# A change to a kernel

A Trainium2 kernel in raw Bass. Each change is traced through the code before it is run; then its result is given, and at the end why.

## The inputs

From the reference program:

~~~python
kernel_name = 'mk_macaron_d1_jaxref_r8_01b902'
~~~

The reference program's inputs, by name, type and shape:

~~~text
L0_attn_x: float32 [1, 1024, 256]
L0_attn_ln1_g: float32 [256]
L0_attn_ln1_b: float32 [256]
L0_attn_ln2_g: float32 [256]
L0_attn_ln2_b: float32 [256]
L0_attn_tm_g: float32 [256]
L0_attn_tm_b: float32 [256]
L0_attn_time_decay: float32 [256]
L0_attn_time_first: float32 [256]
L0_attn_Wk: float32 [256, 256]
L0_attn_Wv: float32 [256, 256]
L0_attn_Wr: float32 [256, 256]
L0_attn_Wo: float32 [256, 256]
L0_attn_bo: float32 [256]
L0_attn_cm_g: float32 [256]
L0_attn_cm_b: float32 [256]
L0_attn_Wck: float32 [256, 1024]
L0_attn_Wcv: float32 [1024, 256]
L0_attn_Wcr: float32 [256, 256]
L0_ffn_norm1_w: float32 [256]
L0_ffn_norm2_w: float32 [256]
L0_ffn_wq: float32 [256, 2048]
L0_ffn_wk: float32 [256, 512]
L0_ffn_wv: float32 [256, 512]
L0_ffn_wo: float32 [2048, 256]
L0_ffn_gate_w: float32 [256, 8]
L0_ffn_w1: float32 [8, 256, 512]
L0_ffn_w3: float32 [8, 256, 512]
L0_ffn_w2: float32 [8, 512, 256]
~~~

## The kernel

This version passes the check below. Parts that the changes do not touch are left out, as marked.

~~~python
from contextlib import ExitStack
import numpy as np
import concourse.bass as bass
from concourse import mybir
F32 = mybir.dt.float32
F32R = mybir.dt.float32r
BF16 = mybir.dt.bfloat16
F16 = mybir.dt.float16
I32 = mybir.dt.int32
U32 = mybir.dt.uint32
ALU = mybir.AluOpType
ACT = mybir.ActivationFunctionType
AX = mybir.AxisListType
P = 128
T, D = 1024, 256
NT, DC = T // P, D // P
HEADS, KVH, HD = 16, 4, 128
REP = HEADS // KVH
E, F = 8, 512
# ... lines 20 to 25 left out
SCALE = float(1.0 / np.sqrt(HD))
# ... lines 27 to 92 left out
        before = [(what, *blocks[n - 1][:2]) for what in ("project", "crossed", "straight", "rotated")] if n else [None] * 4
# ... lines 94 to 116 left out
    for step, before in later:
# ... lines 118 to 123 left out
        for step, (engine, us, at, before) in steps.items():
# ... lines 125 to 137 left out
        engine, us, _, _ = steps[step]
# ... lines 139 to 191 left out
C_KEY, C_THR, C_BEFORE, C_SLOT = 0, 8, 72, 136
C_TOKEN = C_SLOT + NS * E
C_CHOICE = C_TOKEN + NT
C_SPARE = C_CHOICE + TOPK * NT
# ... lines 196 to 198 left out
C_ALL = C_TILE + 24
CHOICES = TOPK * NT
def constants():
# ... lines 202 to 204 left out
    rope = np.concatenate([np.concatenate([cos, cos]), np.concatenate([-sin, sin])], axis=1)
# ... lines 206 to 208 left out
    before = (r[:, None] < r[None, :]).astype(np.float32) / P
    small = np.zeros((P, C_ALL), np.float32)
    e = np.arange(E)
    small[:, C_KEY:C_KEY + E] = E - e
    small[:, C_THR:C_THR + E * E] = np.tile(np.where(e == 0, -1, e), E)
    small[:, C_BEFORE:C_BEFORE + E * E] = (e[None, :] < e[:, None]).ravel()
    small[:, C_SLOT:C_TOKEN] = np.repeat(np.arange(NS), E)
    small[:, C_TOKEN:C_CHOICE] = r[:, None] + P * np.arange(NT)
    small[:, C_CHOICE:C_SPARE] = 1 + r[:, None] + P * np.arange(CHOICES)
    small[:, C_SPARE:C_PLACE] = T + r[:, None]
    small[:, C_PLACE:C_LEFT] = -r[None, :] / P
    small[:, C_TILE:C_TILE + NS] = ROUND + np.arange(NS)
    small[:, C_LEFT:C_TILE] = T - 1 - r[:, None] - P * np.arange(NT)
    return {
        "c_rope": np.ascontiguousarray(rope, np.float32),
        "c_square": np.ascontiguousarray(np.concatenate([ident, mask, before], axis=1)),
        "c_small": small,
    }
def macaron(nc, a, out, scratch):
    rows_dram, sum_dram = scratch
    sums = [sum_dram, out.rearrange("a t d -> (a t) d")]
    with ExitStack() as ctx:
        def sb(name, shape, dt=F32, c=ctx):
            return c.enter_context(nc.sbuf_tensor(name, shape, dt))
# ... lines 233 to 238 left out
            sb("x_place", [P, NT, D], c=phase)
            xs = sb("xs", [P, 2, D], c=phase)
            ys = sb("ys", [P, 2, D], c=phase)
            xsT = sb("xsT", [P, 2, 2, DC, P], F32R, c=phase)
            hid = sb("hid", [P, 2, F], c=phase)
            hidT = sb("hidT", [P, 2, F], c=phase)
        with ExitStack() as phase:
            sb("x_place_too", [P, 2 * NT, D], c=phase)
            cr_high = sb("cr_high", [P, DC, D], F32R, c=phase)
            u = sb("u", [P, D], c=phase)
            vmix = sb("vmix", [P, DC], c=phase)
            keep = sb("keep", [P, DC], c=phase)
            moment = sb("moment", [P, 4, NT, 2], c=phase)
            spreads = sb("spreads", [P, 4, 2, NT], c=phase)
            deviation = sb("deviation", [P, 4, 2, NT], c=phase)
            inverse_of = sb("inverse_of", [P, 4, 2, NT], c=phase)
            offset = sb("offset", [P, 4, NT], c=phase)
        with ExitStack() as phase:
            sb("x_and_hidden_place", [P, 3 * NT, D], c=phase)
            ck_high = sb("ck_high", [P, DC, RI], F32R, c=phase)
        probs = sb("probs", [P, 2, REP, T])
        flat = probs[:].rearrange("p a b t -> p (a b t)")
# ... lines 261 to 267 stand in the diff
        ones16 = sb("ones16", [P, P], BF16)
        ones16x4 = ones16[:].rearrange("p (o n) -> p o n", o=1).broadcast_to([P, 4, P])
        causal = sb("causal", [P, T], BF16)
        ones = sb("ones", [P, P])
        small = sb("small", [P, C_ALL])
        cols = sb("cols", [P, 2, 8])
        gate = sb("gate", [P, DC, E])
        place16 = sb("place16", [P, P], F16)
        stats = sb("stats", [P, NT, 6])
        meanvar = sb("meanvar", [P, NT, 2])
        mean = sb("mean", [P, NT])
        var = sb("var", [P, 2, NT])
        std = sb("std", [P, 2, NT])
        rstd = sb("rstd", [P, 2, NT])
# ... lines 282 to 287 stand in the diff
            values = sb("values", [P, 2, NT, KVH * HD], F32R, c=phase)
            queriesT = sb("queriesT", [P, 2, REP, T], F32R, c=phase)
            straight = sb("straight", [P, 2, HALF], c=phase)
            crossed = sb("crossed", [P, 2, HALF], c=phase)
            probsT = sb("probsT", [P, 3, 2, REP * P], F32R, c=phase)
            attnT = sb("attnT", [P, 2, 2, REP * P], F32R, c=phase)
            w_in = sb("w_in", [P, DC, REP * HD + HD], c=phase)
            with ExitStack() as routing_phase:
                hT = sb("hT", [P, NT, DC, P], c=routing_phase)
            w_qkv = sb("w_qkv", [P, 2, DC, REP * HD + HD], F32R, c=phase)
            wo_in = sb("wo_in", [P, REP, D], c=phase)
            w_o = [sb("w_o_even", [P, 2, REP, D], F32R, c=phase), None]
            with ExitStack() as opening_phase:
# ... lines 301 to 313 stand in the diff
            pick = sb("pick", [P, 2, NT, E], c=phase)
            both = sb("both", [P, NT, E], BF16, c=phase)
            top = sb("top", [P, 2, NT], c=phase)
            key = sb("key", [P, NT], c=phase)
            wts = sb("wts", [P, 2, NT], c=phase)
            cube = sb("cube", [P, NS, E], c=phase)
            tiles = sb("tiles", [P, E], c=phase)
            first = sb("first", [P, E], c=phase)
            slotf = sb("slotf", [P, CHOICES], c=phase)
            tilef = sb("tilef", [P, CHOICES], c=phase)
            placef = sb("placef", [P, CHOICES], c=phase)
            source = sb("source", [P, 3, NS], c=phase)
            token_of = sb("token_of", [P, NS], U32, c=phase)
            row_of = sb("row_of", [P, NS], U32, c=phase)
            ownerf = sb("ownerf", [P, NS], c=phase)
            owner = sb("owner", [P, NS], I32, c=phase)
            with ExitStack() as tiles_phase:
                parts13 = sb("parts13", [P, 2, 2, 2 * DC * F], F32R, c=tiles_phase)
                gated = sb("gated", [P, 2, F], c=tiles_phase)
                in_place = sb("in_place", [P, CHOICES, P], F16, c=tiles_phase)
                marks = sb("marks", [P, CHOICES, NS], F16, c=tiles_phase)
                in_tile = sb("in_tile", [P, CHOICES, NS], F16, c=tiles_phase)
# ... lines 336 to 367 left out
        S = {}
        for name in (
            "square_in consts_in x_in x_in_last cols_in qkv_in wo_in saved base_in spare_in halved halves_in added ids_ready "
# ... lines 371 to 374 left out
            "turn_done probsT_high probsT_low pv_done attnT_high attnT_low squared out_ps out_added "
# ... lines 376 to 389 left out
        sum_tiles = [dst[0:T].rearrange("(t p) d -> p t d", p=P) for dst in sums]
        rows_tiles = rows_dram.rearrange("(t p) d -> p t d", p=P)
        wq_d = a["L0_ffn_wq"].rearrange("(c p) (g n) -> p c g n", p=P, g=KVH)
        wk_d = a["L0_ffn_wk"].rearrange("(c p) (g n) -> p c g n", p=P, g=KVH)
        wv_d = a["L0_ffn_wv"].rearrange("(c p) n -> p c n", p=P)
        wo_d = a["L0_ffn_wo"].rearrange("(g r p) d -> p g r d", p=P, g=KVH)
# ... lines 396 to 399 left out
        def softmax_n(gg, i, hd):
            if gg % KVH == 0 and i < EARLY:
# ... lines 402 to 406 left out
        class Group:
            def __init__(self, f, g, order):
                self.gg = f * KVH + g
                self.users, self.last = slot_users(order)
                self.first = first = order is FIRST
                self.qk0 = 10 * KVH * f + (0 if first else len(_first) + 10 * g + (1 if g else 0))
# ... lines 413 to 420 left out
            def terms(self, block):
# ... lines 422 to 424 left out
                r = self.qk0 - len(_first) * (self.gg // KVH + 1) + n
# ... lines 426 to 437 left out
        def _(sp):
            sp.dma_start(x[:, 0:4, :], x_dram[:, 0:4, :]).then_inc(S["x_in"], 16)
            sp.dma_start(x[:, 4:NT, :], x_dram[:, 4:NT, :]).then_inc(S["x_in_last"], 16)
            def load_constants():
# ... lines 442 to 446 left out
                sp.dma_start(small[:], a["c_small"]).then_inc(S["consts_in"], 16)
# ... lines 448 to 452 left out
            def attention_weights(f):
                def load(g, first=False):
                    gg = f * KVH + g
                    sp.dma_start(w_in[:, :, 0:REP * HD], wq_d[:, :, bass.ds(g, 1), :]).then_inc(S["qkv_in"], 16)
                    sp.dma_start(w_in[:, :, REP * HD:], wk_d[:, :, bass.ds(g, 1), :]).then_inc(S["qkv_in"], 16)
# ... lines 458 to 463 left out
                    sp.dma_start(wo_in[:], wo_d[:, bass.ds(g, 1), :, :]).then_inc(S["wo_in"], 16)
                if f == 0:
                    load(0, True)
                    given = a["L0_attn_x"].rearrange("a t d -> (a t) d")
                    sp.dma_start(sum_dram[0:T], given).then_inc(S["base_in"], 16)
                    for dst in sums:
                        sp.dma_start(dst[T:T + P], given[0:P]).then_inc(S["spare_in"], 16)
                else:
# ... lines 472 to 474 left out
                    sp.dma_start(sum_tiles[1], x).then_inc(S["saved"], 16)
                for g in range(1, KVH):
                    sp.wait_ge(S["w_split"], 2 * (f * KVH + g))
                    sp.wait_ge(S["wo_split"], 2 * (f * KVH + g))
                    load(g)
            def mixing_weights():
                for n, name in enumerate(("ln1_g", "ln1_b", "ln2_g", "ln2_b", "bo", "time_decay")):
                    sp.wait_ge(S["ys_ready"], 7 + n)
                    sp.dma_start(rows[:, n, :], a["L0_attn_" + name].rearrange("(a d) -> a d", a=1)
                                 .broadcast_to([P, D])).then_inc(S["rows_in"], 16)
# ... lines 485 to 496 left out
            def moe(f):
                sp.wait_ge(S["projected_qk"], 10 * KVH * (f + 1))
                load_expert(0)
                sp.wait_ge(S["scores_ready"], SOFT * KVH * (f + 1))
                for e in (1, 5, 6, 7):
                    load_expert(e)
                sp.wait_ge(S["pv_done"], NT * KVH * (f + 1))
# ... lines 504 to 517 left out
            sp.wait_ge(S["saved"], 16)
            sp.wait_ge(S["spare_in"], 16 * 2)
            sp.wait_ge(S["halves_in"], 16 * NT * 2)
            sp.wait_ge(S["added"], 16 * NS * 2)
        @block.gpsimd
        def _(pool):
            def split(g_n, dst, src, arrived, need, signal):
                pool.wait_ge(S[arrived], need * (g_n + 1))
                one = ones[:, 0:1].rearrange("p (a b) -> p a b", a=1).broadcast_to([P, src.shape[1], src.shape[2]])
                pool.tensor_tensor(dst[:, 0], src, one, ALU.mult).then_inc(S[signal], 1)
                pool.wait_ge(S[signal], 2 * g_n + 1)
                pool.tensor_tensor(dst[:, 1], src, dst[:, 0].bitcast(F32), ALU.subtract).then_inc(S[signal], 1)
            def group(f, g, order):
                grp = Group(f, g, order)
                for what, i, k in order["Pool"]:
                    if what == "wo_split":
                        continue
                    if what == "w_split":
                        pool.wait_ge(S["projected_qk"], grp.qk_n(("q1", REP - 1)) + 1)
                        split(grp.gg + 1, w_qkv, w_in[:], "qkv_in", 32, "w_split")
# ... lines 538 to 543 left out
                            pool.wait_ge(S["qk_ready"], n)
                        pool.tensor_tensor(dst[:, 1], direct, dst[:, 0].bitcast(F32), ALU.subtract
                                           ).then_inc(S["qk_ready"], 1)
                        continue
                    pool.wait_ge(S["cross_ready"], n + 1)
                    if what == "times_sines":
                        pool.tensor_tensor(across, across, rope[:, 1, half * HALF:(half + 1) * HALF], ALU.mult
                                           ).then_inc(S["sines_in"], 1)
                        continue
                    r = n - len(_first) * (f + 1)
                    pool.tensor_tensor(across, across, rope[:, 1, half * HALF:(half + 1) * HALF], ALU.mult
                                       ).then_inc(S["rotated"], 1)
                    pool.wait_ge(S["rotated"], 3 * r + 1)
                    pool.wait_ge(S["straight_ready"], n + 1)
                    pool.tensor_tensor(dst[:, 0], direct, across, ALU.add).then_inc(S["rotated"], 1)
                    pool.wait_ge(S["rotated"], 3 * r + 2)
                    pool.tensor_tensor(direct, direct, across, ALU.add).then_inc(S["rotated"], 1)
                    pool.wait_ge(S["rotated"], 3 * r + 3)
                    pool.tensor_tensor(dst[:, 1], direct, dst[:, 0].bitcast(F32), ALU.subtract).then_inc(S["qk_ready"], 1)
                if order is SECOND or order is ORDERS[True]:
                    if g:
                        pool.wait_ge(S["out_ps"], 2 * NT * grp.gg)
# ... lines 566 to 571 stand in the diff
            def value_weights(f):
                pool.wait_ge(S["wv_high"], f + 1)
                pool.tensor_tensor(w_v[:, 1], wv_in[:], w_v[:, 0].bitcast(F32), ALU.subtract).then_inc(S["wv_low"], 1)
            def attention(f):
                if f == 0:
                    first_weights(f)
                value_weights(f)
                if f == 0:
                    pool.wait_ge(S["consts_in"], 16 * 3)
                group(f, 0, FIRST)
                if f == 0:
                    pool.wait_ge(S["qk_ready"], len(_first))
                    pool.wait_ge(S["consts_ready"], 1)
                    split(f * KVH, w_o[0], wo_in[:], "wo_in", 16, "wo_split")
                group(f, 0, SECOND)
# ... lines 587 to 592 stand in the diff
                    pool.wait_ge(S["xs_turned"], NS * f + tau - 1)
# ... lines 594 to 604 stand in the diff
                    pool.wait_ge(S["added"], 16 * (NS * f + tau))
                pool.indirect_dma_start(
# ... lines 607 to 626 stand in the diff
                        gather(f, tau + 2)
                    if tau == 1:
                        pool.wait_ge(S["halves_in"], 16 * NT * (f + 1))
                    if tau:
                        scatter(f, tau - 1)
                scatter(f, NS - 1)
            def rwkv():
                pool.wait_ge(S["kT_ready"], 2 * IC)
                first_weights(1)
                pool.wait_ge(S["wo_split"], 2 * KVH + 1)
                pool.tensor_tensor(w_o[0][:, 1], wo_in[:], w_o[0][:, 0].bitcast(F32), ALU.subtract).then_inc(S["wo_split"], 1)
            attention(0)
            moe(0)
            rwkv()
            attention(1)
            moe(1)
        @block.scalar
        def _(act):
            n_std = [0]
            def sqrt(k=1):
                n_std[0] += 1
                act.wait_ge(S["var_ready"], n_std[0])
                act.activation(std[:, 0:k, :], var[:, 0:k, :], ACT.Sqrt).then_inc(S["std_ready"], 1)
            def group(f, g, order):
                grp = Group(f, g, order)
                gg = grp.gg
                for what, i, k in order["ACT"]:
                    if what == "crossed":
                        n, (_, across), s = grp.qk_n((i, k)), grp.terms((i, k)), grp.slot(("project", i, k))
                        scale = SCALE if i in ("k", "kk") else 1.0
# ... lines 657 to 661 left out
                        act.activation(across[0:64, :], ps[64:128, 2 * s, :], ACT.Copy, scale=scale)
                        act.activation(across[64:128, :], ps[0:64, 2 * s, :], ACT.Copy, scale=scale
                                       ).then_inc(S["cross_ready"], 1)
                    if what == "qk_high":
                        (direct, _), (_, _, dst) = grp.terms((i, k)), qk_place(i, k)
                        act.wait_ge(S["qk_sum"], len(_first) * f + grp.qk[i, k] + 1)
                        act.activation(dst[:, 0], direct, ACT.Copy).then_inc(S["qk_high"], 1)
                    if what == "v_high":
                        act.wait_ge(S["v_done_ps"], NT * f + i + 1)
                        act.activation(values[:, 0, i, :], ps[:, grp.v_bank(i), :], ACT.Copy).then_inc(S["v_high"], 1)
                    if what == "exp":
# ... lines 673 to 676 left out
                        act.activation(probs[:, i % 2, k, 0:w],
                                       ps[:, 2 * slot_n:2 * slot_n + 2, :].rearrange("p b n -> p (b n)")[:, at:at + w], ACT.Exp,
                                       bias=negmax[:, m:m + 1], scale=-1.0, accum_out=rowsum[:, r:r + 1]).then_inc(S["exp_done"], 1)
                    if what == "high":
                        m = turns_before(i) + k
                        act.wait_ge(S["turn_done"], TURNS * gg + m + 1)
                        act.activation(probsT[:, m % 3, 0, :], ps[:, 4 + m % 2, :], ACT.Copy).then_inc(S["probsT_high"], 1)
                    if what == "attn_high":
                        act.wait_ge(S["pv_done"], NT * gg + i + 1)
                        act.activation(attnT[:, i % 2, 0, :], ps[:, 6 + i % 2, :], ACT.Copy).then_inc(S["attnT_high"], 1)
                    if what == "hT_out":
                        act.wait_ge(S["hT_done"], NT * f + i + 1)
                        act.activation(hT[:, i].rearrange("p c n -> p (c n)"), ps[:, i % 3, 0:D], ACT.Copy
                                       ).then_inc(S["hT_out"], 1)
            def first_weights(f):
                act.wait_ge(S["qkv_in"], 32 * (KVH * f + 1))
                act.activation(w_qkv[:, 0], w_in[:], ACT.Copy).then_inc(S["w_split"], 1)
            def value_weights(f):
                act.wait_ge(S["wv_in"], 16 * (f + 1))
                act.activation(w_v[:, 0], wv_in[:], ACT.Copy).then_inc(S["wv_high"], 1)
            def attention(f):
                for t in range(NT):
                    act.wait_ge(S["h_ready"], NT * f + t + 1)
                    act.activation(y[:, t, :], h[:, t, :], ACT.Copy, scale=rstd[:, 1, t:t + 1]).then_inc(S["y_ready"], 1)
                if f == 0:
                    act.wait_ge(S["cols_in"], 16 * 8)
                for half in range(2):
                    act.wait_ge(S["turned"], NT * TURN_OF[f] + 4 * half + 4)
                    for c in range(DC):
                        act.activation(tokT[:, 0, c, half * HALF:(half + 1) * HALF], ps[:, 4 + 2 * half + c, :], ACT.Copy,
                                       scale=cols[:, c, N1:N1 + 1]).then_inc(S["tokT_high"], 1)
                value_weights(f)
                if f:
                    act.wait_ge(S["saved"], 16)
                group(f, 0, FIRST)
                group(f, 0, SECOND)
                for g in range(1, KVH - 1):
                    group(f, g, ORDERS[True])
                group(f, KVH - 1, ORDERS[False])
            def split_up(f, tau, k, e):
# ... lines 717 to 720 left out
                act.activation(parts13[:, par, 0, block], experts[:, bass.ds(e, 1), block], ACT.Copy
                               ).then_inc(S["w13_high"], 1)
            def take_xs(f, tau):
                par = tau % 2
                act.wait_ge(S["xs_turned"], NS * f + tau + 1)
                for c in range(DC):
                    act.activation(xsT[:, par, 0, c, :], ps[:, 4 + par, c * P:(c + 1) * P], ACT.Copy,
                                   scale=cols[:, c, N2:N2 + 1]).then_inc(S["xsT_high"], 1)
# ... lines 729 to 731 left out
                act.activation(gated[:, par, :], ps[:, 2 * par, :], ACT.Silu).then_inc(S["silu_done"], 1)
            def take_hid(f, tau):
                act.wait_ge(S["hid_turned"], NS * f + tau + 1)
                act.activation(hidT[:, tau % 2, :], ps[:, 6, :], ACT.Copy).then_inc(S["hidT_ready"], 1)
            def take_ys(f, tau):
                par = tau % 2
                act.wait_ge(S["down_done"], NS * f + tau + 1)
                if tau >= 2:
                    act.wait_ge(S["added"], 16 * (NS * f + tau - 1))
                else:
                    act.wait_ge(S["slot_wts_ready"], f + 1)
                act.activation(ys[:, par, :], ps[:, 7, 0:D], ACT.Copy, scale=slot_wts[:, tau:tau + 1]).then_inc(S["ys_ready"], 1)
            def expert(f, tau):
                if tau < E:
                    act.wait_ge(expert_in[tau], 48 * (f + 1))
                return act.value_load(owner[0:1, tau:tau + 1], min_val=tau * P // T, max_val=min(tau, E - 1))
            def moe(f):
                sqrt()
                act.wait_ge(S["rstd_ready"], f + 1)
                for t in range(NT):
                    act.activation(rows_out[:, t, :], h[:, t, :], ACT.Copy, scale=rstd[:, 0, t:t + 1]).then_inc(S["rows_ready"], 1)
                for n in range(2):
# ... lines 754 to 761 stand in the diff
                act.wait_ge(S["gap_ready"], f + 1)
                act.activation(key[:], key[:], ACT.Exp).then_inc(S["gap_exp"], 1)
                act.wait_ge(S["owner_ready"], f + 1)
                e = expert(f, 1)
                split_up(f, 1, 0, e)
                take_xs(f, 0)
                split_up(f, 1, 1, e)
                take_xs(f, 1)
                for tau in range(NS):
                    silu(f, tau)
                    if f == 0 and tau == NS - 1:
                        split_cv(0)
                    if 0 < tau < NS - 1:
                        take_xs(f, tau + 1)
                    if tau + 2 < NS:
                        e = expert(f, tau + 2)
                        split_up(f, tau + 2, 0, e)
                    if tau == 0:
                        split_up(f, 2, 1, e)
                    take_hid(f, tau)
                    if tau:
                        take_ys(f, tau - 1)
                    if 0 < tau < NS - 2:
                        split_up(f, tau + 2, 1, e)
                    if f == 0 and tau == NS - 2:
                        for c in range(DC):
                            split_ck(c)
# ... lines 789 to 791 left out
            def split_ck(c):
                act.wait_ge(S["ck_in"], 16 * DC)
                act.activation(ck_high[:, c], Wck[:, c], ACT.Copy).then_inc(S["wk_high"], 1)
            def split_cv(n):
                half = slice(n * IC // 2, (n + 1) * IC // 2)
                act.wait_ge(S["cv_in"], 16 * 2)
                act.activation(cv_high[:, half], Wcv[:, half], ACT.Copy).then_inc(S["wk_high"], 1)
# ... lines 799 to 803 left out
            def normalised(level, t, dst, src):
                return act.activation(dst[:, t, :], src[:, t, :], ACT.Identity, scale=inverse_of[:, level, 0, t:t + 1],
# ... lines 806 to 818 left out
            def take(half):
                act.wait_ge(S["z_turned"], 1 + half)
                for c in range(DC):
                    act.activation(xT[:, c, 1 + half * HALF:1 + (half + 1) * HALF], ps[:, 4 + 2 * half + c, :], ACT.Identity,
                                   scale=cols[:, c, TMG:TMG + 1], bias=cols[:, c, TMB:TMB + 1]).then_inc(S["xT_taken"], 1)
            def mix_shifted(half):
# ... lines 825 to 827 left out
                act.activation(mixT[:, 0, place], xT[:, 0, place], ACT.Copy, scale=keep[:, 0:1]).then_inc(S["mix_half"], 1)
# ... lines 829 to 831 left out
            def high(half):
                for c in range(DC):
                    place = slice(1 + half * HALF, 1 + (half + 1) * HALF)
                    act.wait_ge(S["xT_done"], DC * half + c + 1)
                    act.activation(xT_high[:, c, place], xT[:, c, place], ACT.Copy).then_inc(S["xT_high"], 1)
            def squares(th):
                for ic in range(IC + 1):
# ... lines 839 to 844 left out
                    if ic:
# ... lines 846 to 849 left out
                        act.activation(kT_high[:, ic - 1, :], relu[:, n % 4, :], ACT.Copy).then_inc(S["kT_high"], 1)
# ... lines 851 to 857 left out
            def rwkv():
                act.wait_ge(S["small_in"], 16 * 4)
                act.activation(cr_high[:], Wcr[:], ACT.Copy).then_inc(S["wk_high"], 1)
                act.wait_ge(S["xT_edge"], 1)
                act.activation(xT_high[:, :, 0:1], xT[:, :, 0:1], ACT.Copy).then_inc(S["xT_high"], 1)
                act.wait_ge(S["rows_in"], 16 * 6)
                for t in range(NT):
                    act.activation(decT[:, t, :], rows[:, 5, :], ACT.Exp, scale=small[:, C_LEFT + t:C_LEFT + t + 1]
# ... lines 866 to 897 left out
                act.wait_ge(S["wo_in"], 16 * (KVH + 1))
                act.activation(w_o[0][:, 0], wo_in[:], ACT.Copy).then_inc(S["wo_split"], 1)
# ... lines 900 to 907 left out
        @block.vector
        def _(dve):
            steps = [0]
            def link(ins):
                steps[0] += 1
                ins.then_inc(S["dve_step"], 1)
                dve.wait_ge(S["dve_step"], steps[0])
            n_std = [0]
            n_turn = [0]
            def rstds(k=1):
                n_std[0] += 1
                dve.wait_ge(S["std_ready"], n_std[0])
                link(dve.reciprocal(rstd[:, 0:k, :], std[:, 0:k, :]))
            def aggregate():
                for t in range(NT):
                    last = dve.bn_aggr(meanvar[:, t, :], stats[:, t, :])
                link(last)
            def two_norms(eps1, eps2):
                link(dve.tensor_scalar(var[:, 0, :], meanvar[:, :, 1], eps1, None, ALU.add))
                link(dve.reciprocal(std[:, 0, :], var[:, 0, :]))
                link(dve.tensor_tensor(var[:, 1, :], meanvar[:, :, 1], std[:, 0, :], ALU.mult))
                dve.tensor_scalar(var[:, 1, :], var[:, 1, :], eps2, None, ALU.add).then_inc(S["var_ready"], 1)
# ... lines 930 to 935 stand in the diff
                    for t in range(NT):
                        dve.wait_ge(S["x_in" if t < 4 else "x_in_last"], 16)
                        last = dve.bn_stats(stats[:, t, :], x[:, t, :])
                    link(last)
                aggregate()
                two_norms(EPS, EPS)
                for t in range(NT):
                    dve.tensor_scalar(h[:, t, :], x[:, t, :], meanvar[:, t, 0:1], rstd[:, 0, t:t + 1],
                                      ALU.subtract, ALU.mult).then_inc(S["h_ready"], 1)
                if f == 0:
                    dve.wait_ge(S["square_in"], 16)
                    dve.tensor_copy(square16[:], square[:]).then_inc(S["consts_ready"], 1)
                    link(dve.tensor_copy(causal[:, T - P:T], square[:, 1, :]))
                    dve.wait_ge(S["cols_in"], 16 * 8)
                n_turn[0] += 1
                for half in range(2):
                    place = slice(half * HALF, (half + 1) * HALF)
                    for c in range(DC):
                        dve.wait_ge(S["tokT_high"], 4 * f + 2 * half + c + 1)
                        dve.scalar_tensor_tensor(
                            out=tokT[:, 1, c, place], in0=ps[:, 4 + 2 * half + c, :], scalar=cols[:, c, N1:N1 + 1],
# ... lines 957 to 962 stand in the diff
                group(f, 0, FIRST)
                group(f, 0, SECOND)
                for g in range(1, KVH - 1):
                    group(f, g, ORDERS[True])
                group(f, KVH - 1, ORDERS[False])
                dve.wait_ge(S["out_added"], REP * NT * KVH * (f + 1))
            def group(f, g, order):
                grp = Group(f, g, order)
                gg = grp.gg
                for what, i, k in order["DVE"]:
                    if what == "straight":
                        n, (direct, _), s = grp.qk_n((i, k)), grp.terms((i, k)), grp.slot(("project", i, k))
                        _, half, _ = qk_place(i, k)
                        dve.wait_ge(S["cross_ready"], n + 1)
                        if order is FIRST and grp.qk[i, k] >= 4:
                            dve.wait_ge(S["qk_ready"], n - 3)
                        dve.scalar_tensor_tensor(out=direct, in0=ps[:, 2 * s, :],
                                                 scalar=SCALE if i in ("k", "kk") else 1.0,
                                                 in1=rope[:, 0, half * HALF:(half + 1) * HALF],
                                                 op0=ALU.mult, op1=ALU.mult).then_inc(S["straight_ready"], 1)
                    if what == "qk_sum":
                        n, (direct, across) = grp.qk_n((i, k)), grp.terms((i, k))
# ... lines 985 to 997 left out
                    if what == "max":
# ... lines 999 to 1002 left out
                        dve.tensor_tensor_reduce(out=row, in0=row, in1=causal[:, T - w:T], scale=-1.0, scalar=LARGEST,
# ... lines 1004 to 1016 left out
                    if what == "added":
# ... lines 1018 to 1020 left out
                        for hd in (2 * k, 2 * k + 1):
                            if hd:
                                dve.wait_ge(S["out_added"], REP * (NT * gg + i) + hd)
                            dve.scalar_tensor_tensor(out=h[:, i % NT, :], in0=ps[:, out_bank(i, k, order), (hd % 2) * D:(hd % 2 + 1) * D],
                                                     scalar=rowinv[:, m + hd:m + hd + 1], in1=h[:, i % NT, :],
                                                     op0=ALU.mult, op1=ALU.add).then_inc(S["out_added"], 1)
                        if k == 1 and order is ORDERS[False] and i >= 0:
                            dve.wait_ge(S["out_added"], REP * (NT * gg + i + 1))
                            dve.scalar_tensor_tensor(out=w_in[:, 0, 0:D], in0=h[:, i, :], scalar=1.0 / D, in1=h[:, i, :],
                                                     op0=ALU.mult, op1=ALU.mult, accum_out=var[:, 1, i:i + 1]
                                                     ).then_inc(S["squared"], 1)
            def route(f):
                bc = lambda ap: ap.rearrange("p (t o) -> p t o", o=1).broadcast_to([P, NT, E])
                keys = small[:, C_KEY:C_KEY + E].rearrange("p (o e) -> p o e", o=1).broadcast_to([P, NT, E])
                dve.wait_ge(S["logits_ps"], f + 1)
                logits = ps[:, 3, 0:NT * E].rearrange("p (t e) -> p t e", t=NT)
                for k in range(TOPK):
                    src = logits if k == 0 else work[:]
                    if k == 1:
# ... lines 1040 to 1042 left out
                        link(dve.scalar_tensor_tensor(out=work[:], in0=pick[:, 0], scalar=-BIG, in1=logits,
                                                      op0=ALU.mult, op1=ALU.add))
                    link(dve.tensor_reduce(top[:, k, :], src, AX.X, ALU.max))
                    link(dve.tensor_tensor(pick[:, k], src, bc(top[:, k, :]), ALU.is_equal))
                    link(dve.tensor_tensor(pick[:, k], pick[:, k], keys, ALU.mult))
# ... lines 1048 to 1052 left out
                dve.tensor_tensor(key[:], key[:], rstd[:, 0, :], ALU.mult).then_inc(S["gap_ready"], 1)
                dve.wait_ge(S["routing_ps"], f + 1)
                sq = cube[:, 0:E, :]
                link(dve.tensor_tensor(sq, ps[:, 1, 128:128 + E].rearrange("p (e o) -> p e o", o=1).broadcast_to([P, E, E]),
                                       small[:, C_THR:C_THR + E * E].rearrange("p (e k) -> p e k", e=E), ALU.is_gt))
                link(dve.tensor_reduce(tiles[:], sq, AX.X, ALU.add))
                link(dve.tensor_tensor(sq, tiles[:].rearrange("p (o e) -> p o e", o=1).broadcast_to([P, E, E]),
                                       small[:, C_BEFORE:C_BEFORE + E * E].rearrange("p (e k) -> p e k", e=E), ALU.mult))
                link(dve.tensor_reduce(first[:], sq, AX.X, ALU.add))
                link(dve.tensor_tensor(work[:], ps[:, 1, 0:NT * E].rearrange("p (t e) -> p t e", t=NT),
                                       first[:].rearrange("p (o e) -> p o e", o=1).broadcast_to([P, NT, E]), ALU.add))
                link(dve.tensor_tensor(pick[:], pick[:], work[:].rearrange("p (o t) e -> p o t e", o=1)
                                       .broadcast_to([P, TOPK, NT, E]), ALU.mult))
                link(dve.tensor_reduce(slotf[:], pick[:].rearrange("p k t e -> p (k t) e"), AX.X, ALU.add))
                link(dve.tensor_scalar(tilef[:], slotf[:], (1.0 - P) / (2 * P), ROUND, ALU.add, ALU.add))
                dve.tensor_tensor(in_tile[:], small[:, C_TILE:C_TILE + NS].rearrange("p (o n) -> p o n", o=1).broadcast_to([P, CHOICES, NS]),
                                  tilef[:].rearrange("p (c o) -> p c o", o=1).broadcast_to([P, CHOICES, NS]), ALU.is_equal
# ... lines 1070 to 1073 left out
                dve.tensor_tensor(marks[:], in_tile[:], small[:, C_CHOICE:C_SPARE].rearrange("p (c o) -> p c o", o=1)
                                  .broadcast_to([P, CHOICES, NS]), ALU.mult).then_inc(S["marked"], 1)
# ... lines 1076 to 1081 left out
                dve.tensor_scalar(source[:, 1, :], found, T + 0.5, -float(T), ALU.is_ge, ALU.mult)
                link(dve.scalar_tensor_tensor(out=source[:, 2, :], in0=found, scalar=0.0, in1=small[:, C_SPARE:C_PLACE],
                                              op0=ALU.is_equal, op1=ALU.mult))
# ... lines 1085 to 1088 left out
                link(dve.tensor_tensor(cube[:], small[:, C_SLOT:C_TOKEN].rearrange("p (n e) -> p n e", n=NS),
                                       tiles[:].rearrange("p (o e) -> p o e", o=1).broadcast_to([P, NS, E]), ALU.is_ge))
# ... lines 1091 to 1095 left out
                link(dve.tensor_scalar(wts[:, 1, :], key[:], 1.0, 2.0 / WT, ALU.add, ALU.mult))
                link(dve.reciprocal(wts[:, 0, :], wts[:, 1, :]))
                link(dve.tensor_tensor(wts[:, 1, :], key[:], wts[:, 0, :], ALU.mult))
                both_wts = wts[:].rearrange("p k t -> p (k t)")
                link(dve.tensor_copy(wts16[:, 0, :], both_wts))
                link(dve.scalar_tensor_tensor(out=wts16[:, 1, :], in0=both_wts, scalar=1.0, in1=wts16[:, 0, :],
                                              op0=ALU.mult, op1=ALU.subtract))
                for part in range(2):
                    dve.tensor_tensor(wt_marks[:, part], in_tile[:], wts16[:, part, :].rearrange("p (c o) -> p c o", o=1)
                                      .broadcast_to([P, CHOICES, NS]), ALU.mult).then_inc(S["parts_ready"], 1)
            def slot_weights(f):
                dve.wait_ge(S["slot_wts_ps"], f + 1)
                dve.tensor_scalar(slot_wts[:, 0:NS], ps[:, 7, 256:256 + NS], 1.0 / WT, None, ALU.mult).then_inc(S["slot_wts_ready"], 1)
            def split_up(f, tau, k, e):
                par, block = tau % 2, slice(k * DC * F, (k + 1) * DC * F)
                dve.wait_ge(S["w13_high"], 2 * (NS * f + tau) + k + 1)
                dve.tensor_tensor(parts13[:, par, 1, block], experts[:, bass.ds(e, 1), block],
                                  parts13[:, par, 0, block].bitcast(F32), ALU.subtract).then_inc(S["w13_low"], 1)
            def take_xs(f, tau):
                par = tau % 2
                dve.wait_ge(S["xsT_high"], DC * (NS * f + tau + 1))
                for c in range(DC):
                    dve.scalar_tensor_tensor(
                        out=xsT[:, par, 1, c, :], in0=ps[:, 4 + par, c * P:(c + 1) * P], scalar=cols[:, c, N2:N2 + 1],
                        in1=xsT[:, par, 0, c, :].bitcast(F32), op0=ALU.mult, op1=ALU.subtract).then_inc(S["xsT_ready"], 1)
            def gate_hid(f, tau):
                par = tau % 2
                dve.wait_ge(S["silu_done"], NS * f + tau + 1)
                dve.tensor_tensor(hid[:, par, :], gated[:, par, :], ps[:, 2 * par + 1, :], ALU.mult).then_inc(S["hid_ready"], 1)
            def expert(f, tau):
                if tau < E:
                    dve.wait_ge(expert_in[tau], 48 * (f + 1))
                return dve.value_load(owner[0:1, tau:tau + 1], min_val=tau * P // T, max_val=min(tau, E - 1))
            def moe(f):
                dve.wait_ge(S["squared"], NT * (f + 1))
# ... lines 1131 to 1137 stand in the diff
                split_up(f, 1, 0, e)
                take_xs(f, 0)
                split_up(f, 1, 1, e)
                take_xs(f, 1)
                for tau in range(NS):
                    gate_hid(f, tau)
                    if 0 < tau < NS - 1:
                        take_xs(f, tau + 1)
                    if tau == 0:
                        slot_weights(f)
                    if tau + 2 < NS:
                        e = expert(f, tau + 2)
                        for k in range(2):
                            split_up(f, tau + 2, k, e)
            def mark(ins):
                steps[0] += 1
                ins.then_inc(S["dve_step"], 1)
                return steps[0]
            def moments(level, src, tiles):
                for t in tiles:
                    last = dve.bn_stats(stats[:, t, :], src[:, t, :])
                link(last)
# ... lines 1160 to 1162 left out
            def spread(level, half):
# ... lines 1164 to 1166 left out
                if level == OUTER:
                    dve.tensor_scalar(spreads[:, level, 1, cols4], spread_of, 1.0 + EPS_RWKV, EPS * EPS_RWKV, ALU.mult, ALU.add)
# ... lines 1169 to 1175 left out
            def shift(level, half):
                cols4 = slice(4 * half, 4 * half + 4)
                dve.scalar_tensor_tensor(out=offset[:, level, cols4], in0=moment[:, level, cols4, 0], scalar=-1.0,
                                         in1=inverse_of[:, level, 0, cols4], op0=ALU.mult, op1=ALU.mult
                                         ).then_inc(S["shift_ready"], 1)
            def centred(level, src, gain, tiles):
                for t in tiles:
                    last = dve.scalar_tensor_tensor(out=y[:, t, :], in0=src[:, t, :], scalar=moment[:, level, t, 0:1],
                                                    in1=rows[:, gain, :], op0=ALU.subtract, op1=ALU.mult)
                return mark(last)
            def affine(level, k, bias, half):
                tiles = range(4 * half, 4 * half + 4)
                for t in tiles:
                    last = dve.scalar_tensor_tensor(out=y[:, t, :], in0=y[:, t, :], scalar=inverse_of[:, level, k, t:t + 1],
                                                    in1=rows[:, bias, :], op0=ALU.mult, op1=ALU.add)
# ... lines 1191 to 1193 left out
            def mix(half):
                place, next_place = slice(half * HALF, (half + 1) * HALF), slice(1 + half * HALF, 1 + (half + 1) * HALF)
                for c in (1, 0):
# ... lines 1197 to 1199 left out
                    else:
                        link(dve.tensor_scalar(mixT[:, c, place], xT[:, c, place], keep[:, c:c + 1], None, ALU.mult))
                    last = dve.scalar_tensor_tensor(out=mixT[:, c, place], in0=xT[:, c, next_place], scalar=cols[:, c, TF:TF + 1],
                                                    in1=mixT[:, c, place], op0=ALU.mult, op1=ALU.add)
# ... lines 1204 to 1220 left out
            def low(half):
                place = slice(1 + half * HALF, 1 + (half + 1) * HALF)
                dve.wait_ge(S["z_turned"], 3 + half)
                for c in range(DC):
                    dve.tensor_scalar(xT[:, c, place], ps[:, 4 - 2 * half + c, :], cols[:, c, CMG:CMG + 1], cols[:, c, CMB:CMB + 1],
                                      ALU.mult, ALU.add).then_inc(S["xT_done"], 1)
# ... lines 1227 to 1230 left out
            def squares(th):
                for ic in range(IC + 1):
                    n = th * IC + ic
                    if ic < IC:
                        dve.wait_ge(S["ck_relu"], n + 1)
                        dve.tensor_tensor(relu[:, n % 4, :], relu[:, n % 4, :], relu[:, n % 4, :], ALU.mult).then_inc(S["ck_sq"], 1)
# ... lines 1237 to 1241 left out
            def gated_value(n):
                dve.wait_ge(S["cr_sig"], n + 1)
                dve.wait_ge(S["cv_done"], n + 1)
                link(dve.tensor_tensor(rg[:, n % 4, 0:D], rg[:, n % 4, 0:D], ps[:, 4 + n % 4, 0:D], ALU.mult))
# ... lines 1246 to 1248 left out
            def rwkv():
# ... lines 1250 to 1254 left out
                dve.tensor_scalar(keep[:], cols[:, :, TF], -1.0, 1.0, ALU.mult, ALU.add)
                for c in range(DC):
                    dve.tensor_scalar(Wvg[:, c, :], Wv[:, c, :], cols[:, c, TMG:TMG + 1], None, ALU.mult)
# ... lines 1258 to 1262 left out
                def gate(n):
                    dve.wait_ge(S["r_ready"], n + 1)
                    r2 = rg[:, n, :].rearrange("p (k d) -> p k d", k=2)
                    return mark(dve.tensor_tensor(r2, r2, wide, ALU.mult))
# ... lines 1267 to 1288 left out
                for c in range(DC):
                    dve.scalar_tensor_tensor(out=bdW[:, c, :], in0=ps[:, 2, 0:D], scalar=cols[:, c, TMB:TMB + 1], in1=Wv[:, c, :],
                                             op0=ALU.mult, op1=ALU.mult)
# ... lines 1292 to 1295 left out
                for c in range(DC):
                    last = dve.tensor_tensor(Wvg[:, c, :], ps[:, c, 0:D], Wvg[:, c, :], ALU.mult)
# ... lines 1298 to 1303 left out
                wide = u[:].rearrange("p (o d) -> p o d", o=1).broadcast_to([P, 2, D])
# ... lines 1305 to 1352 left out
        def _(pe):
# ... lines 1354 to 1358 left out
            def attention(f):
# ... lines 1360 to 1369 left out
                for g in range(1, KVH - 1):
                    group(f, g, ORDERS[True])
                group(f, KVH - 1, ORDERS[False])
# ... lines 1373 to 1379 left out
            def group(f, g, order):
# ... lines 1381 to 1383 left out
                for step in order["PE"]:
# ... lines 1385 to 1442 left out
                    if what == "values":
# ... lines 1444 to 1447 left out
                        if k == 0 and (g or i >= 2):
                            pe.wait_ge(S["out_added"], REP * (NT * gg + i - 1))
# ... lines 1450 to 1453 left out
                    if what == "hT":
                        if i == 0:
                            pe.wait_ge(S["exp_done"], softmax_n(gg, NT - 1, REP))
                        pe.wait_ge(S["out_added"], REP * (NT * gg + i + 1))
# ... lines 1458 to 1471 left out
                    if what == "out":
# ... lines 1473 to 1477 left out
                        elif tail:
                            pe.wait_ge(S["out_added"], REP * (NT * gg + i))
                        else:
                            pe.wait_ge(S["out_added"], REP * (NT * gg + i) + 2)
# ... lines 1482 to 1517 left out
            def down(f, tau):
# ... lines 1519 to 1526 left out
                for c in range(FC):
                    place = slice(2 * DC * F + c * D, 2 * DC * F + (c + 1) * D)
                    last = pe.matmul(ps[:, 7, 0:D], hidT[:, tau % 2, c * P:(c + 1) * P],
                                     experts[:, bass.ds(e, 1), place], start=(c == 0), stop=(c == FC - 1))
# ... lines 1531 to 1620 left out
            def rwkv():
# ... lines 1622 to 1639 left out
                for c in range(DC):
                    last = pe.matmul(ps[:, 3, 0:D], vmix[:, c:c + 1].broadcast_to([P, P]), Wo[:, c, :], start=(c == 0), stop=(c == DC - 1))
# ... lines 1642 to 1686 left out
~~~

## The check

Each version is built for the chip and then run in the instruction-level simulator with its race detector on. The run must end, and the outputs must be finite and agree with the reference within bounds. A version can fail by a data race, a semaphore race, a deadlock, NaN or inf, wrong values, a read of memory that it has not written, or a refusal by the build. The simulator fills memory that was never written with NaN and refuses most reads of bytes that still belong to an earlier tile. The race detector takes semaphore waits and drains, with what follows from them, as order. Queue order serves between TensorE's matmuls and transposes, except in the row-tile case below; on another engine it does not order a compute instruction's write after an earlier compute instruction's read, whatever the distance. It also counts as data races, when nothing orders them, two engines on one PSUM bank and 32-partition quadrant, reads included; two matmuls from different row tiles of one tiling mode into one bank and quadrant; and two Pool instructions in which different Q7 cores both read or both write the same 16 partitions, the cores being counted from each operand's start partition. A wait on an engine's compute instruction covers its earlier compute instructions. Most reads of SBUF or PSUM bytes last written under another tensor's name are refused, padding included.

## Change 1, to the kernel above

~~~diff
--- before.py
+++ after.py
@@ -261,7 +261,6 @@
         x = flat[:, 0:NT * D].rearrange("p (t d) -> p t d", t=NT)
         y = flat[:, NT * D:2 * NT * D].rearrange("p (t d) -> p t d", t=NT)
         rows_out = y
-        half_h = x
         square = sb("square", [P, 3, P])
         ident = square[:, 0, :]
         square16 = sb("square16", [P, 3, P], BF16)
@@ -282,6 +281,8 @@
         negmax = sb("negmax", [P, 8])
         rowsum = sb("rowsum", [P, 4 * REP])
         rowinv = sb("rowinv", [P, 4 * REP])
+        token_ids = sb("token_ids", [P, NT], U32)
+        half = sb("half", [P, 8])
         with ExitStack() as phase:
             tokT = sb("tokT", [P, 2, DC, T], F32R, c=phase)
             keysT = sb("keysT", [P, 2, T], F32R, c=phase)
@@ -301,13 +302,13 @@
                 w_v = sb("w_v", [P, 2, DC, KVH * HD], F32R, c=opening_phase)
             w_o[1] = sb("w_o_odd", [P, 2, REP, D], F32R, c=phase)
         wv_in = straight
+        halves = w_in[:].rearrange("p c n -> p (c n)")[:, D:5 * D].rearrange("p (k d) -> p k d", k=4)
         with ExitStack() as phase:
             experts = sb("experts", [P, E, 3 * DC * F], c=phase)
             w1 = experts[:, :, 0:DC * F].rearrange("p e (c n) -> p e c n", c=DC)
             w3 = experts[:, :, DC * F:2 * DC * F].rearrange("p e (c n) -> p e c n", c=DC)
             w2 = experts[:, :, 2 * DC * F:].rearrange("p e (c n) -> p e c n", c=FC)
-            sb("routing_spare", [P, 24], c=phase)
-            token_ids = sb("token_ids", [P, NT], U32, c=phase)
+            sb("routing_spare", [P, 32], c=phase)
             wts16 = sb("wts16", [P, 2, CHOICES], F16, c=phase)
             slot_wts = sb("slot_wts", [P, NS + 1], c=phase)
             work = sb("work", [P, NT, E], c=phase)
@@ -566,6 +567,23 @@
                     else:
                         pool.wait_ge(S["v_done_ps"], NT * (f + 1))
                     split(grp.gg + 1, w_o[(grp.gg + 1) % 2], wo_in[:], "wo_in", 16, "wo_split")
+            def add_halves(f):
+                pool.wait_ge(S["ids_ready"], 1)
+                if f == 0:
+                    pool.wait_ge(S["base_in"], 16)
+                    pool.wait_ge(S["spare_in"], 16 * 2)
+                else:
+                    pool.wait_ge(S["saved"], 16)
+                for t in range(NT):
+                    pool.wait_ge(S["out_added"], REP * (NT * KVH * f + NT * (KVH - 1) + t + 1))
+                    if t == 4:
+                        pool.wait_ge(S["halves_in"], 16 * (NT * f + 4))
+                    pool.tensor_tensor(halves[:, t % 4, :], h[:, t, :], half[:, 0:1].broadcast_to([P, D]), ALU.mult
+                                       ).then_inc(S["halved"], 1)
+                    pool.wait_ge(S["halved"], NT * f + t + 1)
+                    pool.indirect_dma_start(
+                        out=sums[f], out_offset=bass.IndirectOffsetOnAxis(ap=token_ids[:, t:t + 1], axis=0),
+                        in_=halves[:, t % 4, :], in_offset=None, compute_op=ALU.add).then_inc(S["halves_in"], 16)
             def first_weights(f):
                 pool.wait_ge(S["w_split"], 2 * KVH * f + 1)
                 pool.tensor_tensor(w_qkv[:, 1], w_in[:], w_qkv[:, 0].bitcast(F32), ALU.subtract).then_inc(S["w_split"], 1)
@@ -587,6 +605,7 @@
                 for g in range(1, KVH - 1):
                     group(f, g, ORDERS[True])
                 group(f, KVH - 1, ORDERS[False])
+                add_halves(f)
             def gather(f, tau):
                 par = tau % 2
                 if tau >= 2:
@@ -594,11 +613,6 @@
                 pool.indirect_dma_start(
                     out=xs[:, par, :], out_offset=None, in_=rows_dram,
                     in_offset=bass.IndirectOffsetOnAxis(ap=token_of[:, tau:tau + 1], axis=0)).then_inc(xs_in[par], 16)
-            def add_half(f, t):
-                pool.wait_ge(S["halved"], NT * f + t + 1)
-                pool.indirect_dma_start(
-                    out=sums[f], out_offset=bass.IndirectOffsetOnAxis(ap=token_ids[:, t:t + 1], axis=0),
-                    in_=half_h[:, t, :], in_offset=None, compute_op=ALU.add).then_inc(S["halves_in"], 16)
             def scatter(f, tau):
                 pool.wait_ge(S["ys_ready"], NS * f + tau + 1)
                 if NS * f + tau:
@@ -607,20 +621,10 @@
                     out=sums[f], out_offset=bass.IndirectOffsetOnAxis(ap=row_of[:, tau:tau + 1], axis=0),
                     in_=ys[:, tau % 2, :], in_offset=None, compute_op=ALU.add).then_inc(S["added"], 16)
             def moe(f):
-                pool.wait_ge(S["ids_ready"], f + 1)
-                if f == 0:
-                    pool.wait_ge(S["base_in"], 16)
-                    pool.wait_ge(S["spare_in"], 16 * 2)
-                else:
-                    pool.wait_ge(S["saved"], 16)
-                for t in range(NT // 2):
-                    add_half(f, t)
                 pool.wait_ge(S["rows_stored"], 32 * (f + 1))
                 pool.wait_ge(S["token_ready"], f + 1)
                 gather(f, 0)
                 gather(f, 1)
-                for t in range(NT // 2, NT):
-                    add_half(f, t)
                 pool.wait_ge(S["row_ready"], f + 1)
                 for tau in range(NS):
                     if tau + 2 < NS:
@@ -754,8 +758,6 @@
                     half = slice(n * NT // 2, (n + 1) * NT // 2)
                     act.wait_ge(S["rows_ready"], NT * f + (n + 1) * NT // 2)
                     act.dma_start(rows_tiles[:, half, :], rows_out[:, half, :]).then_inc(S["rows_stored"], 16)
-                for t in range(NT):
-                    act.activation(half_h[:, t, :], h[:, t, :], ACT.Copy, scale=0.5).then_inc(S["halved"], 1)
                 act.wait_ge(expert_in[0], 48 * (f + 1))
                 for k in range(2):
                     split_up(f, 0, k, 0)
@@ -930,6 +932,7 @@
                 rstds(2)
             dve.memset(ones[:], 1.0)
             dve.memset(causal[:, 0:T - P], 0.0)
+            dve.memset(half[:], 0.5)
             link(dve.memset(ones16[:], 1.0 / P))
             def attention(f):
                 if f == 0:
@@ -957,6 +960,7 @@
                             in1=tokT[:, 0, c, place].bitcast(F32), op0=ALU.mult, op1=ALU.subtract).then_inc(S["xT_ready"], 2)
                 if f == 0:
                     dve.wait_ge(S["consts_in"], 16 * 3)
+                    dve.tensor_copy(token_ids[:], small[:, C_TOKEN:C_CHOICE]).then_inc(S["ids_ready"], 1)
                     for c in range(DC):
                         dve.tensor_scalar(gate[:, c, :], gate[:, c, :], cols[:, c, N2:N2 + 1], None, ALU.mult
                                           ).then_inc(S["gate_ready"], 1)
@@ -1131,7 +1135,6 @@
                 dve.tensor_scalar(var[:, 0, :], var[:, 1, :], EPS, None, ALU.add).then_inc(S["var_ready"], 1)
                 if f == 0:
                     dve.tensor_copy(place16[:], small[:, C_PLACE:C_PLACE + P])
-                dve.tensor_copy(token_ids[:], small[:, C_TOKEN:C_CHOICE]).then_inc(S["ids_ready"], 1)
                 route(f)
                 dve.wait_ge(S["owner_ready"], f + 1)
                 e = expert(f, 1)
~~~

### Trace

1. The diff, in order.
 - `half_h = x` is removed, an alias inside `probs`.
 - `token_ids` [P, 8] U32 and `half` [P, 8] become permanent buffers.
 - `halves` is a new view of `w_in`, flat columns 256 to 1279, as four slots of 256.
 - `routing_spare` goes from 24 to 32 columns and `token_ids` leaves the MoE phase.
 - `add_halves(f)` is new on Pool: multiply into `halves[:, t % 4]`, increment `halved`, scatter-add into `sums[f]`, increment `halves_in`.
 - It is called at the end of `attention(f)`. `add_half` and its loops leave Pool's `moe`.
 - ACT's `half_h` loop is removed.
 - DVE gains `memset(half)`, and the `token_ids` copy moves into `attention(0)`.

2. Names and shapes. `w_in` is [P, 2, 640], so 1280 floats; `[D:5 * D]` is 256:1280, exactly 4 × 256. The Python local `half` in other functions is local to them, and `add_halves` assigns no `half`, so it reads the tensor. `half[:, 0:1].broadcast_to([P, D])` has the form of the `ones` broadcast in `split`, with all operands in SBUF. It is legal on Pool.

3. Who writes `half` and `token_ids` before Pool reads them? `dve.memset(half[:], 0.5)` stands before the `token_ids` copy on DVE. That copy follows `dve.wait_ge(S["consts_in"], 16 * 3)` and increments `ids_ready` to 1. Pool does `pool.wait_ge(S["ids_ready"], 1)`, and a wait on an engine's compute instruction covers its earlier compute instructions. Nothing shown rewrites either buffer, so 1 serves both halves of the kernel. Closed.

4. Is `h[:, t]` final when Pool reads it? For f=0, t=0 the wait is 4·(24+1)=100; for t=3 it is 112; for t=7 it is 128. DVE's own `squared` step for tile i waits `REP * (NT * gg + i + 1)`, the same numbers with gg=3. For f=1 the values run from 228 to 256. Closed.

5. Slot reuse inside `add_halves`. t=0..3 fill slots 0..3, each scatter issued after `halved` reaches 8f+t+1. At t=4 Pool waits `halves_in` ≥ 16·(8f+4): 64 for f=0, 192 for f=1. Only four DMAs beyond the earlier total have been issued, so the full sum means all four landed. Slots 0..3 are then refilled for t=4..7. No second semaphore source exists, so no intermediate count can stand in. Closed.

6. Earlier users of `w_in`. `load(3)` arrived before group 3's split. Pool's own split reads of `w_in` end in `w_split`, which the projection chain needs before group 3 can reach `out_added`. DVE's square scratch is `w_in[:, 0, 0:D]`, flat 0..255, disjoint from 256..1279. Closed as far as the printed lines go.

7. Base rows in DRAM: Pool waits `base_in` and `spare_in`, or `saved` for f=1, before the first scatter. The waits moved with the code. The later `added` scatters are issued after `pool.wait_ge(S["halves_in"], 16 * NT * (f + 1))` at tau=1. Closed.

8. Lifetime of the bytes after attention. The attention `phase` and the MoE `phase` are consecutive ExitStacks opened at the same stack height, so their bytes alias. Attention offsets per partition from the common base: `tokT` 16384, `keysT` 8192 (24576), `values` 32768 (57344), `queriesT` 32768 (90112), `straight` 4096, `crossed` 4096 (98304), `probsT` 12288 (110592), `attnT` 8192 (118784), then `w_in` 118784..123904. The halves occupy 119808..123904, one slot per 1024 bytes. This takes HALF as T/2.

9. MoE offsets: `experts` is 8·3072·4 = 98304. It ends exactly where `probsT` began, so it spares `w_in`. The routing buffers follow: spare 128, `wts16` 64, `slot_wts` about 96, `work` 256, `pick` 512, `both` 128, `top` 64, `key` 32, `wts` 64, `cube` about 736, and the small rest about 900. That is near 3 KB, so `parts13` starts near 101300. The value of NS is left out, but C_ALL reserves 24 tile columns, so it moves this by little. The old 96+32 bytes became 128, so the layout did not shift.

10. `parts13` is [2, 2, 2048] floats, 8192 bytes per quarter. par 0 high is about 101300..109500, par 0 low ..117700, par 1 high ..125900, par 1 low ..134100. The halves at 119808..123904 lie wholly inside par 1 high. Block k=0 of that quarter, about 117700..121800, covers slot 0 and most of slot 1; block k=1 covers the rest.

11. Who writes par 1 high first? ACT in `moe`: after `act.wait_ge(S["owner_ready"], f + 1)` comes `split_up(f, 1, 0, e)`, whose output is `parts13[:, par, 0, block]` with par=1. Does anything make that write wait for the scatters of t=4..7, which read slots 0..3? They finish only at `halves_in` = 128 for f=0.

12. The waits on `halves_in` in printed lines: Pool at t=4 (64), Pool at tau=1 (128), and SP at the end. ACT has none. ACT's printed waits in `moe` are `rstd_ready`, `rows_ready`, `expert_in`, `gap_ready` and `owner_ready`, produced by DVE, ACT itself, SP loads and the routing chain. The removed ACT loop over `half_h` added no such wait either.

13. Could Pool pass the order on indirectly? Before tau=1 Pool has only issued t=4..7, so even a wait on a Pool gather proves issue, not completion. The Trainium skill's DMA page says the ordering available is the full completion semaphore; queue position is no substitute. At tau=1 Pool does wait for 128, but ACT's `split_up(f, 1, 0, e)` and `split_up(f, 1, 1, e)` both come before its `silu(f, 0)`. They do not depend on that Pool wait.

14. Lines 717 to 720 of ACT's `split_up` are left out, so a wait there cannot be excluded. They are untouched by the diff. Before it, the halves lay in `probs`, so no wait on `halves_in` was needed there for `parts13`. The printed lines show no order.

15. Would the read itself be refused instead? Routing is a long chain of linked DVE steps after `squared`, while each scatter moves only 128 KiB. In simulated time the DMA reads probably precede ACT's write, so values would come out right. The missing order still stands for the race detector.

16. Reload of `w_in` for f=1: `mixing_weights` on SP waits `ys_ready` ≥ 7, and the seventh `take_ys` waits `added` ≥ 80, which comes after Pool's wait for 128. A reload later on SP's queue is therefore ordered; its exact lines are left out.

17. Weighing. Counts, slots, constants and DRAM order hold. The fault is the new home of the halves: scatter reads of `w_in` slots for t=4 and t=5 against ACT's k=0 write of `parts13[:, 1, 0]` in the first MoE, with no semaphore between. It exists on every schedule as missing order. A refused foreign read would need an unusually late DMA. The forecast is a data race in SBUF.

Verdict before the run: it fails with a data race (chance of passing: 14 in 100).

### Result

The version failed with a data race.

~~~text
RaceCondition: Single-core race (core 0)
WRITE(parts13) without proper synchronization with prior op READ(w_in) that updates halves_in to 80, but this WRITE only waited on halves_in >= 0. The prior op is SDMA packets on SWDGE queue 0 (qPoolDynamic) engines 0,1,2,3,4,5,6,7,8,9,10,11,12,13,14,15 (#4 on engine 0).
Prior Instruction I-606 :  PL DMACopy out=[dt.float32@sum_dram_set:[[256, 1152], [1, 256]]] in=[dt.float32@w_in_set+256:[[1280, 128], [1, 256]], dt.uint32@token_ids_set+4:[[8, 128], [1, 1]], R[Pool_last_index_604]] queue=qPoolDynamic mode=Copy oob_is_err=True cce_op=AluOpType.add single_packet=False ant_dge_precooked=False  update:S[halves_in]+=16
Current Instruction I-2335 : ACT Activation out=[dt.float32r@parts13_set+4096:[[8192, 128], [1, 1024]]] in=[dt.float32@experts_set:R[Activation_tmp_2333][[24576, 128], [1, 1024]], 0, 1, 0] func=ActivationFunctionType.Copy  update:S[w13_high]++1
~~~

## Trying a fix

Steps 10 to 12 found it: `token_ids_set+4` and `w_in_set+256` are t=4 in slot 0, raising `halves_in` to 80; `parts13_set+4096` is par 1, high, k=0. ACT must wait for all eight scatters before `split_up(f, 1, 0, e)`; its par 0 writes end below the halves.

~~~diff
--- before.py
+++ after.py
@@ -765,4 +765,5 @@
                 act.activation(key[:], key[:], ACT.Exp).then_inc(S["gap_exp"], 1)
                 act.wait_ge(S["owner_ready"], f + 1)
+                act.wait_ge(S["halves_in"], 16 * NT * (f + 1))
                 e = expert(f, 1)
                 split_up(f, 1, 0, e)
~~~

The wait asks for 128, then 256: every scatter issued up to then. It precedes both ACT blocks of par 1 high, so all four slots are covered. No deadlock is likely, because Pool issues the scatters before its own `moe`, after attention results only. The second attention's increments follow Pool's wait for 128, so they are ordered after the counted ones. The remaining risk is a second race over `w_in` at left-out lines. Chance of passing: 86 in 100.

The patched version passed the check.

The run confirms that ACT's wait removes the reported race and exposes no other; the patched version was not run on a chip. The patch cures the fault and gives up the overlap of ACT's work from its first par 1 copy on with unfinished scatters.

The forecast's "after attention results only" is false: `add_halves` also waits for `ids_ready` and for `base_in` and `spare_in`, or `saved`. As far as the printed lines go, none of these waits for ACT's `moe(f)`.

## Why change 1 failed

Nothing that ACT had waited for ordered its write after the reads of the scatters. The Trainium skill's DMA page gives the full completion semaphore as the ordering for a DMA's data. For its reads, the completion of a later DMA in every ring that it uses serves too, because within one ring a later packet's write comes after an earlier packet's read. ACT had waited for neither before `split_up(f, 1, 0, e)`. Before the change these lines needed no such wait, because the scatters read `half_h = x`, inside `probs`, which `parts13` does not overlap. On a chip a late scatter would add expert weights to the sums; how often that happens was not measured.

The trace in hindsight. Steps 10 to 12 decided it, and they hold but for the list in step 12, which leaves out the waits in ACT's helpers, such as `var_ready` in `sqrt()`; that one comes from DVE and orders nothing after the scatters. Step 13 is wrong that a wait on a Pool gather would prove only issue: the gather's full completion would also show that the earlier scatters had finished reading in each ring that the gather wrote through. ACT's first par 1 copy comes before any printed wait on a gather, so the verdict does not change. Recounting gives 118784 for the start of `w_in`, 119808..123904 for the halves and 8192 bytes per `parts13` quarter, as written.

Step 9 rested on an estimate around NS, and step 14 left open a wait in the omitted lines of `split_up`; the result settles that there was none on `halves_in`. Steps 6 and 16 also leaned on omitted lines about `w_in`; the patched version, which adds only the wait, leaves no race there for the checker.

To carry over. When a change moves a DMA's source into a buffer of a phase that ends soon after, work out which later tensor takes those bytes and check that its first writer is ordered after the DMA's reads. A wait for the DMA's full completion count, by the writer or by something that the writer waits for, does this; a wait on the issuing engine that the writer does not depend on does not.
